# A change to a kernel

A Trainium2 kernel in raw Bass. Each change is traced through the code before it is run; then its result is given, and at the end why.

## The inputs

The reference program's inputs, by name, type and shape:

~~~text
L0_attn_x: float32 [4, 512, 256]
L0_attn_Wq: float32 [256, 256]
L0_attn_bq: float32 [256]
L0_attn_Wk: float32 [256, 256]
L0_attn_bk: float32 [256]
L0_attn_Wv: float32 [256, 256]
L0_attn_bv: float32 [256]
L0_attn_Wo: float32 [256, 256]
L0_attn_bo: float32 [256]
L0_ffn_ln_gamma: float32 [256]
L0_ffn_ln_beta: float32 [256]
L0_ffn_spline_bases: float32 [64, 4, 16]
L0_ffn_spline_slopes: float32 [64, 4, 16]
L0_ffn_output_scale: float32 [64]
~~~

## The kernel

This version passes the check below. Parts that the changes do not touch are left out, as marked.

~~~python
from contextlib import ExitStack
# ... lines 2 to 7 stand in the diff
ACT = mybir.ActivationFunctionType
AX = mybir.AxisListType
P = 128
NB, SEQ, F = 4, 512, 256
T = SEQ // P
NT = NB * T
KC = F // P
H, DH = 4, 64
UB = H * T
NU = NB * UB
NTILE, DS, GRID = 64, 4, 16
# ... lines 19 to 34 stand in the diff
X_STATS, X_NORM = (-16, -15), (-14, -13)
FILLING = ("ft", "o", "yt", "key", "oht", "ga")
POST = {"ft": 1, "o": 3, "stats": 5, "residual": 7, "x1_stats": 8, "yn": 10, "yt": 10, "key": 12,
# ... lines 38 to 44 stand in the diff
def post_slot(name, j):
    at = base_slot(j) + (POST if j < len(GROUPS) - N_LATE else LATE_POST)[name]
    return max(at, post_slot(name, j - 1)) if j else at
def all_fills():
    fills = [(UB * b + at, name, b) for b in range(NB) for name, at in (PREP if b else FIRST_PREP).items()]
    fills += [(post_slot(name, j), name, j) for j in range(len(GROUPS)) for name in FILLING]
    return sorted(fills, key=lambda f: f[0])
FILLS = all_fills()
ORDER = {(name, i): at for at, (_, name, i) in enumerate(FILLS)}
OTHERS = len(FILLS)
LAST_SLOT = post_slot("extremes", len(GROUPS) - 1)
def bank_of(name, i):
    return ORDER[name, i] % 2
def filled_count(name, i):
    return ORDER[name, i] // 2 + 1
def on_dve(g):
    return g % 4 == 3
def sandwich(nc, x, wq, bq, wk, bk, wv, bv, wo, bo, gamma, beta, bases, slopes, oscale, consts, out):
    with ExitStack() as ctx:
        def sb(name, shape, dt=F32):
            return ctx.enter_context(nc.sbuf_tensor(name, shape, dt))
        def sem(name):
            return ctx.enter_context(nc.semaphore(name))
        x_in = sb("x_in", [P, NT, F])
        x1 = sb("x1", [P, NT, F])
        xn = sb("xn", [P, T, F])
        xnT_hi, xnT_lo = sb("xnT_hi", [P, KC, SEQ], F32R), sb("xnT_lo", [P, KC, SEQ], F32R)
        W = {n: sb("w" + n, [P, KC, F]) for n in "qkvo"}
        W_hi = {n: sb(f"w{n}_hi", [P, KC, F], F32R) for n in "qkv"}
        W_lo = {n: sb(f"w{n}_lo", [P, KC, F], F32R) for n in "qkv"}
        bqk = sb("bqk", [P, 2, KC])
        bias_qk = sb("bias_qk", [P, 2, KC])
        bv_rows = sb("bv_rows", [P, F])
        bo_rows = sb("bo_rows", [P, F])
        gbT = sb("gbT", [P, 2, KC])
        cst = sb("cst", [P, CW])
        ident_b = sb("ident_b", [P, P], BF16)
        q_hi, q_lo = sb("q_hi", [P, 2, KC, SEQ], F32R), sb("q_lo", [P, 2, KC, SEQ], F32R)
        k_hi, k_lo = sb("k_hi", [P, 2, KC, SEQ], F32R), sb("k_lo", [P, 2, KC, SEQ], F32R)
# ... lines 84 to 88 left out
        feats = sb("feats", [P, GT, F])
        featsT = sb("featsT", [P, GT, KC, P])
        attn = sb("attn", [P, GT, F])
        yn = sb("yn", [P, GT, F])
        signT = sb("signT", [P, KC, GT * P], BF16)
        route = sb("route", [P, KC, NTILE], BF16)
        slp = sb("slp", [P, KC, GRID])
        ssum = sb("ssum", [P, KC])
        ssgn = sb("ssgn", [P, KC])
        keys = sb("keys", [P, GT, NTILE])
        kmax = sb("kmax", [P, GT])
        onehot = sb("onehot", [P, NT, NTILE], BF16)
        onehotT = sb("onehotT", [NTILE, NT, P], BF16)
        table = sb("table", [NTILE, TW])
        table_rest = sb("table_rest", [NTILE, TW])
        table_b = [sb(f"table_b{i}", [NTILE, TW], BF16) for i in range(3)]
        G = sb("G", [P, NT, TW])
        pick = sb("pick", [P, 2, GT, F])
        far = sb("far", [P, 2, GT, NTILE])
        nsl = sb("nsl", [P, NT, DS])
        xsl = sb("xsl", [P, NT, DS])
        tmn = sb("tmn", [P, 2, GT])
        acc = sb("acc", [P, 2, NTILE])
# ... lines 112 to 116 left out
        mva = sb("mva", [P, NT, 2])
        ra = sb("ra", [P, NT])
# ... lines 119 to 121 left out
        nm1 = sb("nm1", [P, NT])
        r1 = sb("r1", [P, NT])
        vy = sb("vy", [P, NT])
        sy = sb("sy", [P, NT])
        vt = [sb(f"vt{i}", [P, NT]) for i in range(5)]
        mhalf = sb("mhalf", [P, NT])
        phalf = sb("phalf", [P, NT])
        tmm = sb("tmm", [NTILE, 2])
        tmm_rest = sb("tmm_rest", [NTILE, 2])
        tmm_b = [sb(f"tmm_b{i}", [NTILE, 2], BF16) for i in range(3)]
# ... lines 132 to 148 stand in the diff
        put = sb("put", [P, NT, F])
        res = x_in
        psS = [ctx.enter_context(nc.psum_tensor(f"psS{i}", [P, SEQ], F32)) for i in range(NS)]
        psT = ctx.enter_context(nc.psum_tensor("psT", [P, SEQ], F32))
        psV = [ctx.enter_context(nc.psum_tensor(f"psV{i}", [P, SEQ], F32)) for i in range(2)]
        psX = [ctx.enter_context(nc.psum_tensor(f"psX{i}", [P, SEQ], F32)) for i in range(2)]
# ... lines 155 to 161 stand in the diff
        w_lo_ready = {n: sem(f"w{n}_lo_ready") for n in "qkv"}
        bqk_loaded, gbT_loaded, slp_loaded = sem("bqk_loaded"), sem("gbT_loaded"), sem("slp_loaded")
        bo_loaded, table_loaded, stored = sem("bo_loaded"), sem("table_loaded"), sem("stored")
        ones_set, ident_b_ready, table_ready = sem("ones_set"), sem("ident_b_ready"), sem("table_ready")
        bias_ready, ssum_ready, ssgn_ready, route_ready = (sem("bias_ready"), sem("ssum_ready"),
                                                           sem("ssgn_ready"), sem("route_ready"))
        x_stats, x_rstd, xn_ready = sem("x_stats"), sem("x_rstd"), sem("xn_ready")
        filled = [sem("filled0"), sem("filled1")]
        xnT_hi_ready, xnT_ready = sem("xnT_hi_ready"), sem("xnT_ready")
        qk_hi_ready, qk_ready, v_ready = sem("qk_hi_ready"), sem("qk_ready"), sem("v_ready")
        scores_ready, max_ready, probs_ready = sem("scores_ready"), sem("max_ready"), sem("probs_ready")
        turned, turned_act, turned_dve = sem("turned"), sem("turned_act"), sem("turned_dve")
# ... lines 174 to 183 left out
        scales_ready, var3_ready, r3_ready, c_ready = (sem("scales_ready"), sem("var3_ready"),
                                                       sem("r3_ready"), sem("c_ready"))
        rows_ready, put_ready, put_dve, res_ready = (sem("rows_ready"), sem("put_ready"), sem("put_dve"),
                                                     sem("res_ready"))
        dve_chain, pool_chain = sem("dve_chain"), sem("pool_chain")
# ... lines 189 to 193 left out
                    "ft": (featsT_ready, i + 1), "o": (o_copied, i + 1), "yt": (sign_ready, i + 1),
                    "key": (key_copied, i + 1), "oht": (onehotT_ready, i + 1), "ga": (gathered, i + 1)}[name]
        def run(attention, tasks, turned_weights=lambda s: None, evacuate_first=False):
            tasks = sorted(tasks, key=lambda task: task[:2])
            for s in range(min(0, tasks[0][0]), max(LAST_SLOT, NU + WEIGH) + 1):
                now = [task for task in tasks if task[0] == s]
                first = [task for task in now if evacuate_first and task[1] < OTHERS]
                for _, _, step, i in first:
# ... lines 202 to 212 stand in the diff
            return [(s, OTHERS, emit, i)]
        def post(name, emit):
            return [(post_slot(name, j), OTHERS, emit, j) for j in range(len(GROUPS))]
        class Chain:
            def __init__(self, eng, s):
                self.eng, self.s, self.n = eng, s, 0
            def __call__(self, ins):
                self.n += 1
                ins.then_inc(self.s, 1)
                self.eng.wait_ge(self.s, self.n)
        def spread(eng, n):
# ... lines 224 to 231 stand in the diff
            def load_x(b):
                sp.dma_start(x_in[:, T * b:T * b + T], x[b].rearrange("(p t) f -> p t f", t=T)).then_inc(x_loaded, 16)
            load_x(0)
            for n, w in (("q", wq), ("k", wk), ("v", wv)):
                sp.dma_start(W[n][:], w.rearrange("(c p) n -> p c n", p=P)).then_inc(w_loaded[n], 16)
            sp.dma_start(bv_rows[:], bv.unsqueeze(0).broadcast_to([P, F])).then_inc(bv_loaded, 16)
            sp.dma_start(slp[:], slopes.rearrange("(c n) j g -> (n j) c g", c=KC)).then_inc(slp_loaded, 16)
            sp.dma_start(W["o"][:], wo.rearrange("(c p) n -> p c n", p=P)).then_inc(w_loaded["o"], 16)
            sp.dma_start(bo_rows[:], bo.unsqueeze(0).broadcast_to([P, F])).then_inc(bo_loaded, 16)
            with nc.allow_non_contiguous_dma(reason="256 factors, one to a partition"):
                for i, v in enumerate((gamma, beta)):
                    sp.dma_start(gbT[:, i, :], v.rearrange("(c p) -> p c", p=P)).then_inc(gbT_loaded, 16)
            for dst, src in ((table[:, TG:TG + DS * GRID], bases.rearrange("n j g -> n (j g)")),
                             (table[:, TS:TS + DS * GRID], slopes.rearrange("n j g -> n (j g)")),
                             (table[:, TGA:TGA + 1], oscale.unsqueeze(1)),
# ... lines 247 to 252 left out
            for b in range(NB):
                for i in range(2):
                    sp.wait_ge(res_ready, 2 * b + i + 1)
                    sp.dma_start(out[b].rearrange("(p t) f -> p t f", t=T)[:, 2 * i:2 * i + 2],
                                 res[:, T * b + 2 * i:T * b + 2 * i + 2]).then_inc(stored, 16)
            sp.wait_ge(stored, 16 * 2 * NB)
        @block.gpsimd
        def _(pool):
            chain = Chain(pool, pool_chain)
            def x_scale(b):
                pool.wait_ge(x_stats, b + 1)
                chain(pool.tensor_scalar(vt[0][:, 0:T], mvx[:, :, 1], EPS, None, ALU.add))
                pool.tensor_tensor(rx[:], vt[0][:, 0:T], mhalf[:, 0:T], ALU.pow).then_inc(x_rstd, 1)
            def attn_scale(j):
                n, size = GROUPS[j]
                r = slice(n, n + size)
                pool.wait_ge(a_stats, j + 1)
                chain(pool.tensor_scalar(vt[1][:, r], mva[:, r, 1], EPS, None, ALU.add))
                pool.tensor_tensor(ra[:, r], vt[1][:, r], mhalf[:, r], ALU.pow).then_inc(a_rstd, 1)
            def yn_scale(j):
                n, size = GROUPS[j]
                r = slice(n, n + size)
                pool.wait_ge(x1_stats, j + 1)
                chain(pool.tensor_scalar(vt[2][:, r], mv1[:, r, 1], 1.0 + EPS, EPS * EPS, ALU.mult, ALU.add))
                chain(pool.tensor_tensor(r12[:, r], vt[2][:, r], mhalf[:, r], ALU.pow))
                chain(pool.tensor_scalar(nm1[:, r], mv1[:, r, 0], -1.0, None, ALU.mult))
                pool.tensor_tensor(nb12[:, r], nm1[:, r], r12[:, r], ALU.mult).then_inc(x1_scale, 1)
            def later_scales(j):
                n, size = GROUPS[j]
                r = slice(n, n + size)
                chain(pool.tensor_scalar(vt[3][:, r], mv1[:, r, 1], EPS, None, ALU.add))
                chain(pool.tensor_tensor(r1[:, r], vt[3][:, r], mhalf[:, r], ALU.pow))
# ... lines 285 to 290 stand in the diff
                pool.wait_ge(onehot_ready, j + 1)
                if j >= 2:
                    pool.wait_ge(nsl_ready, j - 1)
                for i in range(size):
                    ins = pool.tensor_tensor(pick[:, j % 2, i, :].rearrange("p (n j) -> p n j", j=DS),
                                             yn[:, i, :].rearrange("p (n j) -> p n j", j=DS),
                                             onehot[:, n + i, :].unsqueeze(2).broadcast_to([P, NTILE, DS]),
                                             ALU.mult)
# ... lines 299 to 302 left out
            def split_table(_):
                pool.wait_ge(table_loaded, 16 * 5)
                chain(pool.tensor_copy(table_b[0][:], table[:]))
                chain(pool.tensor_tensor(table_rest[:], table[:], table_b[0][:], ALU.subtract))
                chain(pool.tensor_copy(table_b[1][:], table_rest[:]))
                pool.tensor_tensor(table_b[2][:], table_rest[:], table_b[1][:],
                                   ALU.subtract).then_inc(table_ready, 1)
            tasks = at_slot(0, split_table)
            for b in range(NB):
                tasks += at_slot(UB * b + X_STATS[1], x_scale, b)
# ... lines 313 to 327 stand in the diff
                act.wait_ge(filled[bank_of(name, i)], filled_count(name, i))
                return psX[bank_of(name, i)]
            def xn_turned(c):
                def step(b):
                    ps = await_fill(f"xt{c}", b)
                    act.copy(xnT_hi[:, c, :], ps[:]).then_inc(xnT_hi_ready, 1)
                return step
            def projected(name, m):
# ... lines 336 to 341 left out
            def feats_turned(j):
                size = GROUPS[j][1]
                ps = await_fill("ft", j)
                act.copy(featsT[:, 0:size].rearrange("p t c q -> p (t c q)"),
                         ps[:, 0:size * F]).then_inc(featsT_ready, 1)
            def normalize_y(j):
                n, size = GROUPS[j]
# ... lines 349 to 355 left out
            def signs(j):
                size = GROUPS[j][1]
                ps = await_fill("yt", j)
                for c in range(KC):
# ... lines 360 to 362 left out
            def onehot_turned(j):
                n, size = GROUPS[j]
                ps = await_fill("oht", j)
                act.copy(onehotT[:, n:n + size, :].rearrange("q n p -> q (n p)"),
                         ps[0:NTILE, :].bitcast(BF16)[:, 0:size * P]).then_inc(onehotT_ready, 1)
            def rows_gathered(j):
                n, size = GROUPS[j]
                ps = await_fill("ga", j)
                act.copy(G[:, n:n + size, :].rearrange("p n w -> p (n w)"),
# ... lines 372 to 378 left out
            def copy_turned(g):
# ... lines 380 to 382 left out
                act.copy(probsT[:, g % 4, :], psT[:]).then_inc(turned_act, 1)
            def attention(s):
                if s < NU:
                    exp(s)
            def turned_weights(s):
                if 0 <= s - TURN < NU and not on_dve(s - TURN):
                    copy_turned(s - TURN)
            act.dma_start(cst[:], consts).then_inc(consts_loaded, 16)
            with nc.allow_non_contiguous_dma(reason="256 biases, one to a partition"):
                for i, v in enumerate((bq, bk)):
# ... lines 393 to 400 left out
            def slope_signs(_):
                act.wait_ge(ssum_ready, 1)
                act.activation(ssgn[:], ssum[:], ACT.Sign).then_inc(ssgn_ready, 1)
                act.wait_ge(gbT_loaded, 32)
            tasks = evacuate("xt0", xn_turned(0)) + evacuate("xt1", xn_turned(1))
            for m in range(KC):
                tasks += evacuate(f"q{m}", projected("q", m)) + evacuate(f"k{m}", projected("k", m))
            tasks += evacuate("ft", feats_turned) + post("yn", normalize_y) + evacuate("yt", signs)
# ... lines 409 to 415 stand in the diff
                                   scale=c1[:, n:n + 1]).then_inc(rows_ready, 1)
        @block.vector
        def _(dve):
            chain = Chain(dve, dve_chain)
            def await_fill(name, i):
                dve.wait_ge(filled[bank_of(name, i)], filled_count(name, i))
                return psX[bank_of(name, i)]
            def aggregate(mean_var, six, count, done):
# ... lines 424 to 426 left out
            def x_statistics(at):
                b, i = at
# ... lines 429 to 435 left out
            def x_norm(at):
                b, i = at
                dve.wait_ge(x_rstd, b + 1)
                for t in (2 * i, 2 * i + 1):
                    ins = dve.tensor_scalar(xn[:, t, :], x_in[:, T * b + t, :], mvx[:, t, 0:1],
                                            rx[:, t:t + 1], ALU.subtract, ALU.mult)
                ins.then_inc(xn_ready, 1)
            def xn_low(c):
                def step(b):
                    ps = await_fill(f"xt{c}", b)
                    dve.wait_ge(xnT_hi_ready, 2 * b + c + 1)
                    dve.tensor_tensor(xnT_lo[:, c, :], ps[:], xnT_hi[:, c, :], ALU.subtract).then_inc(xnT_ready, 1)
                return step
            def projected_low(name, m):
                def step(b):
# ... lines 451 to 453 left out
                    dve.scalar_tensor_tensor(out=lo[:, b % 2, m, :], in0=ps[:], scalar=bias_qk[:, i, m:m + 1],
                                             in1=hi[:, b % 2, m, :], op0=ALU.add,
                                             op1=ALU.subtract).then_inc(qk_ready, 1)
                return step
            def values(name, t0):
                def step(b):
                    ps = await_fill(name, b)
                    for t in (t0, t0 + 1):
                        ins = dve.tensor_tensor(
                            V[:, b % 2, t, :, 0:DH],
                            ps[:, (t - t0) * F:(t - t0 + 1) * F].rearrange("p (h d) -> p h d", h=H),
                            bv_rows[:].rearrange("p (h d) -> p h d", h=H), ALU.add)
                    ins.then_inc(v_ready, 1)
                return step
            def row_max(g):
                dve.wait_ge(scores_ready, g + 1)
                dve.tensor_reduce(nmax[:, g % 8:g % 8 + 1], psS[g % NS][:], AX.X, ALU.max,
                                  negate=True).then_inc(max_ready, 1)
            def copy_turned(g):
# ... lines 473 to 475 left out
                dve.tensor_copy(probsT[:, g % 4, :], psT[:]).then_inc(turned_dve, 1)
            def head_norm(n):
# ... lines 478 to 480 left out
                at = next(n - n0 for n0, size in GROUPS if n0 <= n < n0 + size)
                dve.tensor_tensor(feats[:, at, :].rearrange("p (h d) -> p h d", h=H), o[:, :, 0:DH],
                                  rsum[:, n % 2, :].unsqueeze(2).broadcast_to([P, H, DH]),
                                  ALU.mult).then_inc(feats_ready, 1)
            def attn_copy(j):
                size = GROUPS[j][1]
# ... lines 487 to 489 left out
                dve.tensor_tensor(attn[:, 0:size, :], ps[:, 0:size * F].rearrange("p (t f) -> p t f", t=size),
                                  bo_rows[:].unsqueeze(1).broadcast_to([P, size, F]),
                                  ALU.add).then_inc(o_copied, 1)
            def attn_statistics(j):
                n, size = GROUPS[j]
# ... lines 495 to 498 left out
                aggregate(lambda t: mva[:, n + t, :], st6a, size, a_stats)
            def residual(j):
                n, size = GROUPS[j]
                dve.wait_ge(a_rstd, j + 1)
                for i in range(size):
                    ins = dve.scalar_tensor_tensor(out=x1[:, n + i, :], in0=attn[:, i, :],
                                                   scalar=ra[:, n + i:n + i + 1], in1=x_in[:, n + i, :],
                                                   op0=ALU.mult, op1=ALU.add)
                ins.then_inc(x1_ready, 1)
            def x1_statistics(j):
                n, size = GROUPS[j]
# ... lines 510 to 514 left out
            def choose(j):
                n, size = GROUPS[j]
                ps = await_fill("key", j)
                ks = keys[:, 0:size, :]
                dve.tensor_tensor(ks, ps[:, 0:size * NTILE].rearrange("p (t n) -> p t n", t=size),
                                  tie.unsqueeze(1).broadcast_to([P, size, NTILE]), ALU.add).then_inc(key_copied, 1)
                dve.wait_ge(key_copied, j + 1)
                chain(dve.tensor_reduce(kmax[:, 0:size], ks, AX.X, ALU.max))
                dve.tensor_tensor(onehot[:, n:n + size, :], ks,
                                  kmax[:, 0:size].unsqueeze(2).broadcast_to([P, size, NTILE]),
                                  ALU.is_equal).then_inc(onehot_ready, 1)
                dve.wait_ge(onehot_ready, j + 1)
                dve.tensor_scalar(far[:, j % 2, 0:size, :], onehot[:, n:n + size, :], -2 * FAR, FAR, ALU.mult, ALU.add)
            def picked_features(j):
                n, size = GROUPS[j]
                dve.wait_ge(picked, j + 1)
                dve.tensor_reduce(nsl[:, n:n + size, :], pick[:, j % 2, 0:size, :].rearrange("p t (n j) -> p t j n", j=DS),
                                  AX.X, ALU.add).then_inc(nsl_ready, 1)
            def extremes(j):
                n, size = GROUPS[j]
                r = slice(n, n + size)
                dve.wait_ge(nsl_ready, j + 1)
                dve.wait_ge(gathered, j + 1)
                chain(dve.tensor_tensor(xsl[:, r, :], nsl[:, r, :], G[:, r, TBE:TBE + DS], ALU.mult))
                chain(dve.tensor_tensor(xsl[:, r, :], xsl[:, r, :], G[:, r, TBT:TBT + DS], ALU.add))
                dve.tensor_reduce(tmn[:, 0, 0:size], xsl[:, r, :], AX.X, ALU.min)
                chain(dve.tensor_reduce(tmn[:, 1, 0:size], xsl[:, r, :], AX.X, ALU.max, negate=True))
# ... lines 542 to 550 left out
            def attention(s):
                if s < NU:
                    row_max(s)
            def turned_weights(s):
                if 0 <= s - TURN < NU and on_dve(s - TURN):
                    copy_turned(s - TURN)
            def low_parts(_):
                for n, f in (("q", 0.5), ("k", 1.0), ("v", 1.0)):
                    dve.wait_ge(w_loaded[n], 16)
                    dve.wait_ge(w_hi_ready[n], 1)
                    dve.scalar_tensor_tensor(out=W_lo[n][:].rearrange("p c f -> p (c f)"),
                                             in0=W[n][:].rearrange("p c f -> p (c f)"), scalar=f,
                                             in1=W_hi[n][:].rearrange("p c f -> p (c f)"),
                                             op0=ALU.mult, op1=ALU.subtract).then_inc(w_lo_ready[n], 1)
                dve.wait_ge(bias_ready, 1)
                dve.wait_ge(bv_loaded, 16)
            def route_signs(_):
                dve.wait_ge(slp_loaded, 16)
                dve.tensor_reduce(ssum[:], slp[:], AX.X, ALU.add).then_inc(ssum_ready, 1)
# ... lines 570 to 572 left out
            def route_matrix(_):
                dve.wait_ge(ssgn_ready, 1)
                for c in range(KC):
                    ins = dve.tensor_scalar(route[:, c, :], rmask[:, c, :], ssgn[:, c:c + 1], None, ALU.mult)
# ... lines 577 to 579 left out
            for n in range(NT):
                tasks += at_slot(H * n + H + WEIGH, head_norm, n)
# ... lines 582 to 590 left out
            for m in range(KC):
                tasks += evacuate(f"q{m}", projected_low("q", m)) + evacuate(f"k{m}", projected_low("k", m))
            tasks += evacuate("va", values("va", 0)) + evacuate("vb", values("vb", 2))
            run(attention, tasks, turned_weights)
            dve.wait_ge(accT_ready, 1)
            chain(dve.tensor_reduce(tmm[:], psT[0:NTILE, 0:2 * P].rearrange("p (e n) -> p e n", e=2),
                                    AX.X, ALU.min))
            chain(dve.tensor_copy(tmm_b[0][:], tmm[:]))
            chain(dve.tensor_tensor(tmm_rest[:], tmm[:], tmm_b[0][:], ALU.subtract))
            chain(dve.tensor_copy(tmm_b[1][:], tmm_rest[:]))
            dve.tensor_tensor(tmm_b[2][:], tmm_rest[:], tmm_b[1][:], ALU.subtract).then_inc(tmm_ready, 1)
            dve.wait_ge(lohi_filled, 1)
            chain(dve.tensor_copy(lohi[:], psS[0][:, 0:2 * NT].rearrange("p (n e) -> p n e", e=2)))
            chain(dve.scalar_tensor_tensor(out=rden[:], in0=lohi[:, :, 1], scalar=-1.0,
                                           in1=lohi[:, :, 0], op0=ALU.mult, op1=ALU.subtract))
            chain(dve.tensor_scalar(rden[:], rden[:], 1e-8, None, ALU.add))
            dve.reciprocal(rden[:], rden[:])
            chain(dve.tensor_tensor(u16[:], xsl[:], lohi[:, :, 0].unsqueeze(2).broadcast_to([P, NT, DS]),
                                    ALU.subtract))
# ... lines 610 to 680 stand in the diff
                def step(i):
                    at = ORDER[name, i]
                    if at >= 2:
                        pe.wait_ge(*copied_out(FILLS[at - 2][1], FILLS[at - 2][2]))
                    pe.wait_ge(*source(i))
                    emit(psX[at % 2], i).then_inc(filled[at % 2], 1)
                return step
            def turn_xn(c):
# ... lines 689 to 693 left out
            def parts(out, a_hi, a_lo, b_hi, b_lo, first, last):
                pe.matmul(out, a_hi, b_lo, start=first, stop=False)
                pe.matmul(out, a_lo, b_hi, start=False, stop=False)
                return pe.matmul(out, a_hi, b_hi, start=False, stop=last)
            def project(name, m):
                cols = slice(m * P, (m + 1) * P)
                def emit(ps, b):
                    if b == 0 and m == 0:
                        pe.wait_ge(w_lo_ready[name], 1)
                    for c in range(KC):
                        ins = parts(ps[:], W_hi[name][:, c, cols], W_lo[name][:, c, cols],
                                    xnT_hi[:, c, :], xnT_lo[:, c, :], c == 0, c == KC - 1)
                    return ins
                return emit
            def project_v(t0):
                def emit(ps, b):
                    if b == 0 and t0 == 0:
                        pe.wait_ge(w_lo_ready["v"], 1)
                    for t in (t0, t0 + 1):
                        rows = slice(t * P, (t + 1) * P)
                        for c in range(KC):
                            ins = parts(ps[:, (t - t0) * F:(t - t0 + 1) * F], xnT_hi[:, c, rows],
                                        xnT_lo[:, c, rows], W_hi["v"][:, c, :], W_lo["v"][:, c, :],
                                        c == 0, c == KC - 1)
                    return ins
                return emit
            def turn_feats(ps, j):
                for i in range(GROUPS[j][1]):
                    for c in range(KC):
                        ins = pe.transpose(ps[:, i * F + c * P:i * F + (c + 1) * P],
                                           feats[:, i, c * P:(c + 1) * P], ident)
                return ins
            def project_o(ps, j):
                if j == 0:
                    pe.wait_ge(w_loaded["o"], 16)
                for i in range(GROUPS[j][1]):
                    for c in range(KC):
                        ins = pe.matmul(ps[:, i * F:(i + 1) * F], featsT[:, i, c, :], W["o"][:, c, :],
                                        start=(c == 0), stop=(c == KC - 1))
                return ins
            def turn_yn(ps, j):
                for c in range(KC):
                    for i in range(GROUPS[j][1]):
# ... lines 737 to 739 left out
            def key_sums(ps, j):
                if j == 0:
                    pe.wait_ge(route_ready, 1)
                for i in range(GROUPS[j][1]):
                    for c in range(KC):
                        ins = pe.matmul(ps[:, i * NTILE:(i + 1) * NTILE], signT[:, c, i * P:(i + 1) * P],
                                        route[:, c, :], start=(c == 0), stop=(c == KC - 1))
                return ins
            def turn_onehot(ps, j):
                n, size = GROUPS[j]
                if j == 0:
                    pe.wait_ge(ident_b_ready, 1)
                for i in range(size):
                    ins = pe.transpose(ps[0:NTILE, :].bitcast(BF16)[:, i * P:(i + 1) * P],
                                       onehot[:, n + i, :], ident_b[:])
                return ins
            def gather_rows(ps, j):
                n, size = GROUPS[j]
# ... lines 758 to 764 left out
            def scores(g):
                b, h, t = g // UB, g % H, g % UB // H
                if t == 0 and h % 2 == 0:
                    pe.wait_ge(qk_ready, 4 * b + h + 2)
                if g >= NS:
                    pe.wait_ge(probs_ready, g - NS + 1)
                rows = slice(DH * (h % 2), DH * (h % 2) + DH)
                m, qs = h // 2, slice(t * P, (t + 1) * P)
# ... lines 773 to 782 stand in the diff
                    copied(g - 1)
                for k in range(T):
                    ins = pe.transpose(psT[:, k * P:(k + 1) * P], probs[:, g % 4, k * P:(k + 1) * P], ident)
                ins.then_inc(turned, 1)
            def weighted(g):
                b, h, n = g // UB, g % H, g // H
                copied(g)
                if g % UB == 0:
                    pe.wait_ge(v_ready, 2 * b + 2)
                if h == 0 and n >= 2:
                    pe.wait_ge(feats_ready, n - 1)
                for k in range(T):
                    ins = pe.matmul(psV[n % 2][:, h * (DH + 1):(h + 1) * (DH + 1)],
                                    probsT[:, g % 4, k * P:(k + 1) * P], V[:, b % 2, k, h, :],
                                    start=(k == 0), stop=(k == T - 1))
                ins.then_inc(pv_done, 1)
# ... lines 799 to 808 stand in the diff
                return lambda j: (s, j + 1)
            steps = {
                "xt0": fill("xt0", turn_xn(0), by_batch(xn_ready, 2)),
                "xt1": fill("xt1", turn_xn(1), by_batch(xn_ready, 2)),
                "va": fill("va", project_v(0), by_batch(xnT_ready, 2)),
                "vb": fill("vb", project_v(2), by_batch(xnT_ready, 2)),
                "ft": fill("ft", turn_feats, lambda j: (feats_ready, sum(GROUPS[j]))),
                "o": fill("o", project_o, by_group(featsT_ready)),
                "yt": fill("yt", turn_yn, by_group(yn_ready)),
                "key": fill("key", key_sums, by_group(sign_ready)),
                "oht": fill("oht", turn_onehot, by_group(onehot_ready)),
                "ga": fill("ga", gather_rows, by_group(onehotT_ready)),
            }
            for m in range(KC):
                for name in "qk":
                    steps[f"{name}{m}"] = fill(f"{name}{m}", project(name, m), by_batch(xnT_ready, 2))
            pe.wait_ge(consts_loaded, 16)
# ... lines 826 to 832 stand in the diff
            ins.then_inc(accT_ready, 1)
            pe.wait_ge(tmm_ready, 1)
            for n in range(NT):
                for k in (2, 1, 0):
                    ins = pe.matmul(psS[0][:, 2 * n:2 * n + 2], onehotT[:, n, :], tmm_b[k][:],
                                    start=(k == 2), stop=(k == 0))
            ins.then_inc(lohi_filled, 1)
_INS = ["L0_attn_x", "L0_attn_Wq", "L0_attn_bq", "L0_attn_Wk", "L0_attn_bk", "L0_attn_Wv", "L0_attn_bv",
        "L0_attn_Wo", "L0_attn_bo", "L0_ffn_ln_gamma", "L0_ffn_ln_beta", "L0_ffn_spline_bases",
        "L0_ffn_spline_slopes", "L0_ffn_output_scale"]
def shape_constants(np):
    c = np.zeros((P, CW), np.float32)
    c[:, 0:P] = np.eye(P)
    feature = np.arange(KC)[None, :, None] * P + np.arange(P)[:, None, None]
    tile = np.arange(NTILE)[None, None, :]
    mask = (1024 * (feature // (F // NCL) == tile // (NTILE // NCL)) + 8 * (feature // DS == tile))
# ... lines 849 to 855 stand in the diff
    import concourse.bacc as _bacc
    from concourse.bass_utils import run_bass_kernel_spmd as _run
    nc = _bacc.Bacc("TRN2", target_bir_lowering=False, num_devices=1)
    arrays = {f"in_{n}": _np.ascontiguousarray(inputs[n]) for n in _INS}
    arrays["in_shape_constants"] = shape_constants(_np)
    args = [nc.dram_tensor(n, a.shape, mybir.dt.from_np(a.dtype), kind="ExternalInput").ap()
            for n, a in arrays.items()]
    args.append(nc.dram_tensor("out_dram", (NB, SEQ, F), F32, kind="ExternalOutput").ap())
# ... lines 864 to 866 left out
~~~

## The check

Each version is built for the chip and then run in the instruction-level simulator with its race detector on. The run must end, and the outputs must be finite and agree with the reference within bounds. A version can fail by a data race, a semaphore race, a deadlock, NaN or inf, wrong values, a read of memory that it has not written, or a refusal by the build. The simulator fills memory that was never written with NaN and refuses most reads of bytes that still belong to an earlier tile.

## Change 1, to the kernel above

~~~diff
--- before.py
+++ after.py
@@ -2,6 +2,7 @@
 import concourse.bass as bass
 from concourse import mybir
 F32 = mybir.dt.float32
+I32 = mybir.dt.int32
 F32R = mybir.dt.float32r
 BF16 = mybir.dt.bfloat16
 ALU = mybir.AluOpType
@@ -19,16 +20,20 @@
 NCL = 8
 EPS = 1e-5
 FAR = 1e38
-MAGIC = 1.5 * 2.0 ** 23
 TW = 2 * DS * GRID + 1 + 2 * DS
 TG, TS, TGA, TBE = 0, DS * GRID, 2 * DS * GRID, 2 * DS * GRID + 1
 TBT = TBE + DS
-CW = P + KC * NTILE + NTILE + GRID
+CW = P + KC * NTILE + NTILE
 GROUPS = [(n, 2) for n in range(0, NT - 2, 2)] + [(NT - 2, 1), (NT - 1, 1)]
 GT = 2
-CHUNKS = [(0, NT // 2), (NT // 2, NT // 2)]
+HALVES = [(0, NT // 2), (NT // 2, NT // 2)]
+BY_POOL = 6
 WARM_UP = 30
-TURN, WEIGH = 3, 4
+WHEN = (0, 2, 1)
+TURN = 3
+PE_ORDER = "wt"
+PE_ORDER2 = ""
+WEIGH = 5
 NS = 3
 PREP = {"xt0": -12, "xt1": -11, "q0": -10, "k0": -8, "q1": -7, "k1": -5, "va": -4, "vb": -3}
 FIRST_PREP = {"xt0": -12, "xt1": -11, "q0": -10, "k0": -9, "q1": -8, "k1": 0, "va": 1, "vb": 2}
@@ -38,7 +43,7 @@
         "oht": 14, "ga": 15, "picked": 15, "later": 16, "extremes": 17}
 LATE_POST = {"ft": 1, "o": 2, "stats": 3, "residual": 4, "x1_stats": 4, "yn": 4, "yt": 4, "key": 5,
              "oht": 6, "ga": 7, "picked": 7, "later": 8, "extremes": 8}
-N_LATE = 3
+N_LATE = 0
 def base_slot(j):
     n, size = GROUPS[j]
     return (n + size) * H - 1 + WEIGH
@@ -132,17 +137,14 @@
         lohi = sb("lohi", [P, NT, 2])
         rden = sb("rden", [P, NT])
         u16 = sb("u16", [P, NT, DS])
-        gi = sb("gi", [P, NT, DS])
-        over = sb("over", [P, NT, DS])
-        xloc = sb("xloc", [P, NT, DS])
-        piece = sb("piece", [P, NT * DS // 2, GRID])
-        hit = sb("hit", [P, NT // 2, 2 * DS, GRID])
-        coef = sb("coef", [P, NT, 2 * DS])
+        bit = sb("bit", [P, 2, NT, DS])
         delta = sb("delta", [P, NT, DS])
         sq = sb("sq", [P, NT, DS])
         s1 = sb("s1", [P, NT])
         s2 = sb("s2", [P, NT])
         r3 = sb("r3", [P, NT])
+        ym = sb("ym", [P, NT])
+        shift = sb("shift", [P, NT])
         c1 = sb("c1", [P, NT])
         c0 = sb("c0", [P, NT])
         rows_b = sb("rows_b", [P, NT, F])
@@ -155,7 +157,6 @@
         ident = cst[:, 0:P]
         rmask = cst[:, P:P + KC * NTILE].rearrange("p (c n) -> p c n", c=KC)
         tie = cst[:, P + KC * NTILE:P + KC * NTILE + NTILE]
-        steps16 = cst[:, P + KC * NTILE + NTILE:CW]
         x_loaded, consts_loaded, bv_loaded = sem("x_loaded"), sem("consts_loaded"), sem("bv_loaded")
         w_loaded = {n: sem("w_loaded_" + n) for n in "qkvo"}
         w_hi_ready = {n: sem(f"w{n}_hi_ready") for n in "qkv"}
@@ -202,11 +203,14 @@
                     step(i)
                 if s >= 0:
                     attention(s)
-                for task in now:
-                    if task not in first:
-                        task[2](task[3])
-                if s >= 0:
-                    turned_weights(s)
+                for when in WHEN:
+                    if when == 2:
+                        if s >= 0:
+                            turned_weights(s)
+                        continue
+                    for task in now:
+                        if task not in first and (task[1] >= OTHERS) == when:
+                            task[2](task[3])
         def evacuate(name, emit):
             return [(at + 1, ORDER[name, i], emit, i) for at, filled_by, i in FILLS if filled_by == name]
         def at_slot(s, emit, i=0):
@@ -224,8 +228,6 @@
             return eng.tensor_tensor(put[:, n, :].rearrange("p (n j) -> p n j", j=DS),
                                      onehot[:, n, :].unsqueeze(2).broadcast_to([P, NTILE, DS]),
                                      delta[:, n:n + 1, :].broadcast_to([P, NTILE, DS]), ALU.mult)
-        def by_pool(n):
-            return n % 3 == 2
         block = ctx.enter_context(nc.Block())
         @block.sync
         def _(sp):
@@ -285,6 +287,8 @@
                 chain(pool.tensor_tensor(vt[4][:, r], r1[:, r], r1[:, r], ALU.mult))
                 chain(pool.tensor_tensor(vy[:, r], vt[4][:, r], mv1[:, r, 1], ALU.mult))
                 chain(pool.tensor_scalar(vt[3][:, r], vy[:, r], EPS, None, ALU.add))
+                pool.tensor_tensor(ym[:, r], nm1[:, r], r1[:, r], ALU.mult)
+                pool.tensor_tensor(shift[:, r], mva[:, r, 0], ra[:, r], ALU.mult)
                 pool.tensor_tensor(sy[:, r], vt[3][:, r], phalf[:, r], ALU.pow).then_inc(scales_ready, 1)
             def pick_features(j):
                 n, size = GROUPS[j]
@@ -313,15 +317,12 @@
             tasks += post("stats", attn_scale) + post("x1_stats", yn_scale) + evacuate("key", pick_features)
             tasks += post("later", later_scales)
             run(lambda s: None, tasks)
-            for k, (n0, size) in enumerate(CHUNKS):
+            pool.wait_ge(var3_ready, 1)
+            for n0, size in HALVES:
                 r = slice(n0, n0 + size)
-                pool.wait_ge(var3_ready, k + 1)
                 pool.tensor_tensor(r3[:, r], s2[:, r], mhalf[:, r], ALU.pow).then_inc(r3_ready, 1)
-            for k, (n0, size) in enumerate(CHUNKS):
-                pool.wait_ge(c_ready, k + 1)
-                for n in range(n0, n0 + size):
-                    if by_pool(n):
-                        spread(pool, n).then_inc(put_ready, 1)
+            for n in range(NT - BY_POOL, NT):
+                spread(pool, n).then_inc(put_ready, 1)
         @block.scalar
         def _(act):
             def await_fill(name, i):
@@ -409,7 +410,7 @@
             tasks += evacuate("oht", onehot_turned) + evacuate("ga", rows_gathered)
             tasks += at_slot(1, slope_signs)
             run(attention, tasks, turned_weights, evacuate_first=True)
-            for k, (n0, size) in enumerate(CHUNKS):
+            for k, (n0, size) in enumerate(HALVES):
                 act.wait_ge(c_ready, k + 1)
                 for n in range(n0, n0 + size):
                     act.activation(rows_b[:, n, :], x1[:, n, :], ACT.Identity, bias=c0[:, n:n + 1],
@@ -610,71 +611,62 @@
             chain(dve.tensor_tensor(u16[:], u16[:], rden[:].unsqueeze(2).broadcast_to([P, NT, DS]), ALU.mult))
             chain(dve.tensor_scalar(u16[:], u16[:], 0.0, 1.0 - 1e-6, ALU.max, ALU.min))
             chain(dve.tensor_scalar(u16[:], u16[:], float(GRID), None, ALU.mult))
-            chain(dve.tensor_scalar(gi[:], u16[:], MAGIC, MAGIC, ALU.add, ALU.subtract))
-            chain(dve.tensor_tensor(over[:], gi[:], u16[:], ALU.is_gt))
-            chain(dve.tensor_tensor(gi[:], gi[:], over[:], ALU.subtract))
-            dve.tensor_tensor(xloc[:], u16[:], gi[:], ALU.subtract)
-            def evaluate(k, n0, size):
-                r = slice(n0, n0 + size)
-                pc = piece[:, 0:size * DS, :]
-                ht = hit[:, 0:size]
-                chain(dve.tensor_tensor(pc, gi[:, r, :].rearrange("p n j -> p (n j)").unsqueeze(2)
-                                        .broadcast_to([P, size * DS, GRID]),
-                                        steps16.unsqueeze(1).broadcast_to([P, size * DS, GRID]), ALU.is_equal))
-                pcf = pc.rearrange("p (n j) g -> p n (j g)", j=DS)
-                for e in range(2):
-                    ins = dve.tensor_tensor(ht[:, :, e * DS:(e + 1) * DS, :].rearrange("p n j g -> p n (j g)"),
-                                            G[:, r, e * DS * GRID:(e + 1) * DS * GRID], pcf, ALU.mult)
+            half = GRID // 2
+            while half:
+                now = bit[:, half.bit_length() % 2]
+                chain(dve.tensor_scalar(now, u16[:], float(half), None, ALU.is_ge))
+                for e, first in ((0, TG), (1, TS)):
+                    pieces = G[:, :, first:first + DS * GRID].rearrange("p n (j g) -> p n j g", j=DS)
+                    ins = dve.copy_predicated(pieces[:, :, :, 0:half],
+                                              now.bitcast(I32).unsqueeze(3).broadcast_to([P, NT, DS, half]),
+                                              pieces[:, :, :, half:2 * half])
+                    if e == 0:
+                        dve.scalar_tensor_tensor(out=u16[:], in0=now, scalar=-float(half), in1=u16[:],
+                                                 op0=ALU.mult, op1=ALU.add)
                 chain(ins)
-                chain(dve.tensor_reduce(coef[:, r, :], ht, AX.X, ALU.add))
-                chain(dve.tensor_tensor(delta[:, r, :], coef[:, r, DS:2 * DS], xloc[:, r, :], ALU.mult))
-                chain(dve.tensor_tensor(delta[:, r, :], delta[:, r, :], coef[:, r, 0:DS], ALU.add))
-                chain(dve.tensor_tensor(delta[:, r, :], delta[:, r, :],
-                                        G[:, r, TGA:TGA + 1].broadcast_to([P, size, DS]), ALU.mult))
-                dve.tensor_reduce(s1[:, r], delta[:, r, :], AX.X, ALU.add)
-                chain(dve.tensor_tensor(sq[:, r, :], nsl[:, r, :],
-                                        sy[:, r].unsqueeze(2).broadcast_to([P, size, DS]), ALU.mult))
-                chain(dve.scalar_tensor_tensor(out=sq[:, r, :], in0=sq[:, r, :], scalar=2.0, in1=delta[:, r, :],
-                                               op0=ALU.mult, op1=ALU.add))
-                dve.tensor_scalar(s1[:, r], s1[:, r], 1.0 / F, None, ALU.mult)
-                chain(dve.tensor_tensor(sq[:, r, :], sq[:, r, :], delta[:, r, :], ALU.mult))
-                dve.tensor_tensor(c0[:, r], s1[:, r], s1[:, r], ALU.mult)
-                chain(dve.tensor_reduce(s2[:, r], sq[:, r, :], AX.X, ALU.add))
-                chain(dve.scalar_tensor_tensor(out=s2[:, r], in0=s2[:, r], scalar=1.0 / F, in1=vy[:, r],
-                                               op0=ALU.mult, op1=ALU.add))
-                dve.scalar_tensor_tensor(out=s2[:, r], in0=s2[:, r], scalar=EPS, in1=c0[:, r],
-                                         op0=ALU.add, op1=ALU.subtract).then_inc(var3_ready, 1)
-            def constants(k, n0, size):
+                half //= 2
+            base = G[:, :, TG:TG + DS * GRID].rearrange("p n (j g) -> p n j g", j=DS)[:, :, :, 0]
+            slope = G[:, :, TS:TS + DS * GRID].rearrange("p n (j g) -> p n j g", j=DS)[:, :, :, 0]
+            chain(dve.tensor_tensor(delta[:], slope, u16[:], ALU.mult))
+            chain(dve.tensor_tensor(delta[:], delta[:], base, ALU.add))
+            dve.wait_ge(scales_ready, len(GROUPS))
+            dve.tensor_tensor(sq[:], nsl[:], sy[:].unsqueeze(2).broadcast_to([P, NT, DS]), ALU.mult)
+            chain(dve.tensor_tensor(delta[:], delta[:], G[:, :, TGA:TGA + 1].broadcast_to([P, NT, DS]), ALU.mult))
+            chain(dve.scalar_tensor_tensor(out=sq[:], in0=sq[:], scalar=2.0, in1=delta[:],
+                                           op0=ALU.mult, op1=ALU.add))
+            dve.tensor_reduce(s1[:], delta[:], AX.X, ALU.add)
+            chain(dve.tensor_tensor(sq[:], sq[:], delta[:], ALU.mult))
+            dve.tensor_scalar(s1[:], s1[:], 1.0 / F, None, ALU.mult)
+            chain(dve.tensor_reduce(s2[:], sq[:], AX.X, ALU.add))
+            dve.tensor_tensor(c0[:], s1[:], s1[:], ALU.mult)
+            chain(dve.scalar_tensor_tensor(out=s2[:], in0=s2[:], scalar=1.0 / F, in1=vy[:],
+                                           op0=ALU.mult, op1=ALU.add))
+            dve.scalar_tensor_tensor(out=s2[:], in0=s2[:], scalar=EPS, in1=c0[:],
+                                     op0=ALU.add, op1=ALU.subtract).then_inc(var3_ready, 1)
+            dve.tensor_tensor(ym[:], ym[:], s1[:], ALU.subtract)
+            by_dve = NT - BY_POOL
+            spread_first = 5
+            for n in range(spread_first):
+                spread(dve, n).then_inc(put_dve, 1)
+            for k, (n0, size) in enumerate(HALVES):
                 r = slice(n0, n0 + size)
                 dve.wait_ge(r3_ready, k + 1)
-                dve.tensor_tensor(delta[:, r, :], delta[:, r, :],
-                                  r3[:, r].unsqueeze(2).broadcast_to([P, size, DS]), ALU.mult)
-                chain(dve.tensor_tensor(c1[:, r], r1[:, r], r3[:, r], ALU.mult))
-                dve.tensor_tensor(s1[:, r], s1[:, r], r3[:, r], ALU.mult)
-                dve.tensor_tensor(s2[:, r], mva[:, r, 0], ra[:, r], ALU.mult)
-                chain(dve.tensor_tensor(c0[:, r], nm1[:, r], c1[:, r], ALU.mult))
-                chain(dve.tensor_tensor(c0[:, r], c0[:, r], s1[:, r], ALU.subtract))
-                chain(dve.tensor_tensor(c0[:, r], c0[:, r], s2[:, r], ALU.subtract))
-                dve.tensor_scalar(c1[:, r], c1[:, r], 1.0, None, ALU.add).then_inc(c_ready, 1)
-            def finish(n0, size):
-                for n in range(n0, n0 + size):
-                    if not by_pool(n):
-                        spread(dve, n).then_inc(put_dve, 1)
-                for n in range(n0, n0 + size):
-                    dve.wait_ge(rows_ready, n + 1)
-                    if by_pool(n):
-                        dve.wait_ge(put_ready, (n + 1) // 3)
-                    else:
-                        dve.wait_ge(put_dve, n + 1 - (n + 1) // 3)
-                    ins = dve.tensor_tensor(res[:, n, :], rows_b[:, n, :], put[:, n, :], ALU.add)
-                    if n % 2:
-                        ins.then_inc(res_ready, 1)
-            dve.wait_ge(scales_ready, len(GROUPS))
-            for k, (n0, size) in enumerate(CHUNKS):
-                evaluate(k, n0, size)
-            for k, (n0, size) in enumerate(CHUNKS):
-                constants(k, n0, size)
-                finish(n0, size)
+                dve.tensor_tensor(c1[:, r], r1[:, r], r3[:, r], ALU.mult)
+                chain(dve.tensor_tensor(c0[:, r], ym[:, r], r3[:, r], ALU.mult))
+                dve.tensor_scalar(c1[:, r], c1[:, r], 1.0, None, ALU.add)
+                dve.tensor_tensor(c0[:, r], c0[:, r], shift[:, r], ALU.subtract).then_inc(c_ready, 1)
+                for n in range(max(n0, spread_first), min(n0 + size, by_dve)):
+                    spread(dve, n).then_inc(put_dve, 1)
+            for n in range(NT):
+                if n < by_dve:
+                    dve.wait_ge(put_dve, n + 1)
+                else:
+                    dve.wait_ge(put_ready, n + 1 - by_dve)
+                dve.wait_ge(rows_ready, n + 1)
+                ins = dve.scalar_tensor_tensor(out=res[:, n, :], in0=put[:, n, :], scalar=r3[:, n:n + 1],
+                                               in1=rows_b[:, n, :], op0=ALU.mult, op1=ALU.add)
+                if n % 2:
+                    ins.then_inc(res_ready, 1)
         @block.tensor
         def _(pe):
             def fill(name, emit, source):
@@ -773,10 +765,11 @@
                 parts(psS[g % NS][:], q_hi[rows, b % 2, m, qs], q_lo[rows, b % 2, m, qs],
                       k_hi[rows, b % 2, m, :], k_lo[rows, b % 2, m, :], True, True).then_inc(scores_ready, 1)
             def copied(g):
+                by_dve = sum(on_dve(i) for i in range(g + 1))
                 if on_dve(g):
-                    pe.wait_ge(turned_dve, g // 4 + 1)
+                    pe.wait_ge(turned_dve, by_dve)
                 else:
-                    pe.wait_ge(turned_act, (g + 1) - (g + 1) // 4)
+                    pe.wait_ge(turned_act, g + 1 - by_dve)
             def transposes(g):
                 pe.wait_ge(probs_ready, g + 1)
                 if g >= 1:
@@ -799,10 +792,17 @@
             def attention(s):
                 if s < NU:
                     scores(s)
-                if 0 <= s - WEIGH < NU:
-                    weighted(s - WEIGH)
-                if 0 <= s - TURN < NU:
-                    transposes(s - TURN)
+                for what in PE_ORDER:
+                    if what == "w" and 0 <= s - WEIGH < NU:
+                        weighted(s - WEIGH)
+                    if what == "t" and 0 <= s - TURN < NU:
+                        transposes(s - TURN)
+            def attention2(s):
+                for what in PE_ORDER2:
+                    if what == "w" and 0 <= s - WEIGH < NU:
+                        weighted(s - WEIGH)
+                    if what == "t" and 0 <= s - TURN < NU:
+                        transposes(s - TURN)
             def by_batch(s, per):
                 return lambda b: (s, per * (b + 1))
             def by_group(s):
@@ -826,7 +826,7 @@
             for _ in range(WARM_UP):
                 pe.transpose(psT[:, 0:P], ident, ident)
             pe.wait_ge(ones_set, 1)
-            run(attention, [(at, ORDER[name, i], steps[name], i) for at, name, i in FILLS])
+            run(attention, [(at, ORDER[name, i], steps[name], i) for at, name, i in FILLS], attention2)
             pe.wait_ge(acc_ready, 1)
             for e in range(2):
                 ins = pe.transpose(psT[0:NTILE, e * P:(e + 1) * P], acc[:, e, :], ident)
@@ -849,7 +849,6 @@
     c[:, P:P + KC * NTILE] = mask.reshape(P, KC * NTILE)
     n = np.arange(NTILE)
     c[:, P + KC * NTILE:P + KC * NTILE + NTILE] = 128 * (NCL - 1 - n // NCL) + (NCL - 1 - n % NCL)
-    c[:, P + KC * NTILE + NTILE:] = np.arange(GRID)
     return c
 def kernel(**inputs):
     import numpy as _np
~~~

### Trace

1. The hunks in order.
- `I32` is added.
- `MAGIC` and the `GRID` columns of `CW` go; `CHUNKS` becomes `HALVES`; `BY_POOL`, `WHEN`, `PE_ORDER` and `PE_ORDER2` are new; `WEIGH` goes from 4 to 5.
- `N_LATE` becomes 0.
- `gi`, `over`, `xloc`, `piece`, `hit` and `coef` go; `bit`, `ym` and `shift` come.
- `steps16` goes.
- `run` orders its tasks by `WHEN`.
- `by_pool` goes.
- Pool's `later_scales` writes `ym` and `shift`; its tail waits once on `var3_ready` and spreads tiles 10 to 15.
- ACT's tail loops over `HALVES`.
- The DVE tail selects pieces in `G` with `copy_predicated`, then forms `c0`, `c1`, `put` and `res`.
- PE: `copied`, `attention`, `attention2` and the `run` call change.
- `shape_constants` loses its last columns.

2. Space and constants. `hit` alone was 8*8*16*4 = 4096 bytes per partition; `bit` is 2*16*4*4 = 512, and `ym` and `shift` are 64 each. SBUF use shrinks. `CW` and `shape_constants` drop the same 16 columns, so the shapes agree.

3. Slots. Could three fills now fall in one slot, making PE wait for a DVE evacuation that sits behind `row_max(s + 1)`? `base_slot` gives 12, 20, 28, 36, 44, 52, 60, 64, 68.
- `ft` falls at 13, 21, ..., 61, 65, 69; `o` at 15, ..., 63, 67, 71.
- `yt` falls at 22, ..., 70, 74, 78; `key` at 24, ..., 72, 76, 80.
- `oht` falls at 26, ..., 74, 78, 82; `ga` at 27, ..., 75, 79, 83.
- Prep for batches 1 to 3 falls at 4-13, 20-29 and 36-45.

The fullest slots hold two: 13 (`vb`, `ft`), 22 (`q0`, `yt`), 24 (`k0`, `key`), 67 (`ga`, `o`), 74 and 78. Hence `FILLS[at - 2]` is always in an earlier slot and is evacuated at the latest in slot s, after `row_max(s)`, whose `scores(s)` PE issues before its fills. No cycle arises there.

4. Sources at the late groups.
- `head_norm(15)` is at 4*15+4+5 = 69 and `ft` of group 8 at 69; DVE reaches it after `copy_turned(66)`, which is out of range.
- `ga` at base+15 needs the ACT evacuation of `oht` at base+15, which `evacuate_first` places first.
- `yt` at base+10 needs `normalize_y` at base+10, after only that slot's `exp` and copy, both fed by PE's earlier `attention(s)`.
- `LAST_SLOT` is 68+17 = 85, and `run` ends at slot 85, so no task is dropped.

5. Single buffers reused four slots apart.
- `attn`: `residual(7)` is at 71 and `attn_copy(8)` at 72, both on DVE.
- `featsT`: `o` of group 7 is at 67, before `ft` of group 8 at 69 on PE; matmuls complete in program order, so `filled` for that `ft` covers the read.
- `signT`: `key` of 7 at 76 precedes `yt` of 8 at 78.
- `yn`: the pick of 7 is at 77 and the normalize of 8 at 78; the wait inside `normalize_y` is left out.

6. `WHEN = (0, 2, 1)`. `(task[1] >= OTHERS) == when` picks evacuations at 0 and others at 1; 2 is the turned copy. Each task runs once. PE passes `attention2`, which does nothing because `PE_ORDER2` is empty. With `PE_ORDER = "wt"`, slot s does `weighted(s-5)` and then `transposes(s-3)`; they need copies from slots s-2 and s-1. `copied(3)` gives `by_dve` 1, the old `g // 4 + 1`; `copied(4)` gives 5-1 = 4, as before.

7. Pool's `later_scales`. `ym` reads `nm1` and `r1`, each followed by a chain wait. `shift` reads `ra`, written in `attn_scale` without a chain. Is that ordered? `residual` on DVE waits `a_rstd`, DVE's `x1_statistics` follows in slot base+8, and `yn_scale` on Pool waits `x1_stats`. The path closes it. `scales_ready` is raised on the later `sy`, and DVE waits for 9.

8. Piece selection. `half` runs 8, 4, 2, 1 and `bit` index 0, 1, 0, 1. `now` is 1.0 or 0.0, nonzero or zero as int32. Output `pieces[..., 0:half]` and data `pieces[..., half:2 * half]` are disjoint. Every operand has three free dimensions and starts at partition 0. The skill page on SBUF keeps the partition count apart from the step pairs, so the partition dimension takes none of them. `chain(ins)` ends each trip after the `u16` update and both copies. `u16` is below 16, so index 0 ends with the piece of floor(u) and `u16` with the fraction. `G` was gathered before `extremes` waited `gathered`.

9. Algebra. Old `c0` was nm1*r1*r3 - s1*r3 - mva*ra; new is (nm1*r1 - s1)*r3 - shift, the same. `put` loses `r3`, and the final `scalar_tensor_tensor` multiplies it in. Values agree.

10. Counts. `put_dve`: tiles 0-4, then 5-7 in half 0, then 8-9 in half 1, total 10. `put_ready`: 6 from Pool, waited as n+1-10. Pool reads `delta` after `var3_ready`, raised later on DVE than the last `delta` write.

11. DVE tail, same-engine reads.
- `s1`, `sq`, `c0` and `s2`: between each writer and its reader stands a chained instruction that waits; `s1` scaled is followed by the chained `s2` reduction.
- `ym`: `dve.tensor_tensor(ym[:], ym[:], s1[:], ALU.subtract)` has no increment and no chain. Next come five `spread(dve, n).then_inc(put_dve, 1)` with no wait, then `dve.wait_ge(r3_ready, k + 1)`, then unchained `c1`, then `chain(dve.tensor_tensor(c0[:, r], ym[:, r], r3[:, r], ALU.mult))`.

Does `r3_ready` cover `ym`? Pool raises it after `var3_ready`, which DVE raised on the instruction before the `ym` write. It does not. The chain's wait follows the read. So on half 0 no semaphore orders the `ym` write with its read.

12. Does the distance matter? The Trainium skill's VectorE page says a DVE read-after-write needs a semaphore or, on the chip, one intervening op; six stand here, so silicon likely reads the new value. The check uses a race detector, however. The kernel itself waits `put_dve` for its own much earlier writes, which suggests that distance alone is not counted as order. Half 1 is covered by half 0's chain wait.

13. Weighing. Slots, counts, algebra and legality close. The one uncovered access is `ym` between its subtract and the first `c0`, unordered on every schedule by semaphores. The forecast is a data race on `ym`, with the doubt that the detector may accept in-order DVE instructions with others between.

Verdict before the run: it fails with a data race (chance of passing: 36 in 100).

### Result

The version failed with a data race.

~~~text
RaceCondition: Single-core race (core 0)
READ(ym) without proper synchronization with prior op WRITE(ym) which is DVE instruction #452, but this READ is only synchronized with DVE instructions through #451.
Prior Instruction I-1773 : DVE TensorTensor out=[dt.float32@ym_set:[[16, 128], [1, 16]]] in=[dt.float32@ym_set:[[16, 128], [1, 16]], dt.float32@s1_set:[[16, 128], [1, 16]]] op=AluOpType.subtract 
Current Instruction I-1781 : DVE TensorTensor out=[dt.float32@c0_set:[[16, 128], [1, 8]]] in=[dt.float32@ym_set:[[16, 128], [1, 8]], dt.float32@r3_set:[[16, 128], [1, 8]]] op=AluOpType.mult  update:S[dve_chain]++1
~~~

## Trying a fix

Step 11 found this fault: I-1773, DVE #452, is the unchained `ym` subtract; I-1781 is half 0's `c0` multiply. `r3_ready` orders only through #451, which raised `var3_ready`. `chain` at the write supplies a completion wait and covers both halves.

~~~diff
--- before.py
+++ after.py
@@ -644,5 +644,5 @@
             dve.scalar_tensor_tensor(out=s2[:], in0=s2[:], scalar=EPS, in1=c0[:],
                                      op0=ALU.add, op1=ALU.subtract).then_inc(var3_ready, 1)
-            dve.tensor_tensor(ym[:], ym[:], s1[:], ALU.subtract)
+            chain(dve.tensor_tensor(ym[:], ym[:], s1[:], ALU.subtract))
             by_dve = NT - BY_POOL
             spread_first = 5
~~~

The chain increments `dve_chain` on the subtract and waits for it before the spreads, so both reads of `ym` are ordered. Its count is kept by the `Chain` object and nothing else waits on it there, so no deadlock arises. The later `c1`, `c0`, `put` and `res` accesses have waits that cover them. The remaining risk is a value error from the piece selection, which the race stopped the check from comparing; the algebra agrees. Chance of passing: 90 in 100.

The patched version passed the check.

The pass confirms that the wait removes the race and that the values agree within bounds; the patched version was not run on a chip. The patch cures the fault rather than quieting the check: the subtract now completes before `c0` reads `ym`. It gives up the freedom to issue the first spread while the subtract is still in flight. No other printed place shows the same slip.

## Why change 1 failed

The checker wants a wait or an explicit drain between a DVE write and a later DVE read of it, and the instructions in between do not serve, as the message shows; in raw Bass, waits between instructions of the same engine are often required. Before the change there was no `ym`: `c0` was built from `nm1` and a chained `c1`.

On a chip, harm is unlikely (not run): the Trainium skill's VectorE page measured that one intervening DVE op removes the stale read, and six stand between. AWS's compiler still treats such a read as needing a semaphore.

The trace in hindsight. The forecast before the run was right, and step 11 decided it. Step 12 guessed that distance does not count as order; the message settles that for the checker.

Step 3 is false in its list, "The fullest slots hold two: 13 (`vb`, `ft`), 22 ... 78". Slot 21 also holds two (`xt1` of batch 2 and `ft`), as do 27, 29 and others. The maximum of two stands.

Step 4 is false in "after only that slot's `exp` and copy": `evacuate_first` puts ACT's evacuations of that slot, such as `ft` of group 1 at slot 22, before `exp`. They take fills of the slot before, so its conclusion stands.

Step 5 left `normalize_y` open on left-out lines. The pass of the patched version settles the doubts about slots and piece selection for the simulator.

To carry over. When a DVE write is added after the instruction whose semaphore starts a round trip through another engine, check whether the returning wait covers that write. Here it covered only instructions through the one that raised `var3_ready`, so the later `ym` write needed another wait that covers it before the read.
